# A change to a kernel

A Trainium2 kernel in raw Bass. Each change is traced through the code before it is run; then its result is given, and at the end why.

## The inputs

From the reference program:

~~~python
kernel_name = 'mk_adaln_d1_jaxref_r4_8b40f5'
~~~

The reference program's inputs, by name, type and shape:

~~~text
L0_attn_x: float32 [4, 1024, 256]
L0_attn_Wq: float32 [256, 256]
L0_attn_bq: float32 [256]
L0_attn_Wk: float32 [256, 256]
L0_attn_bk: float32 [256]
L0_attn_Wv: float32 [256, 256]
L0_attn_bv: float32 [256]
L0_ffn_gate_w: float32 [256, 8]
L0_ffn_dense_1_w: float32 [8, 1024, 256]
L0_ffn_dense_1_b: float32 [8, 1024]
L0_ffn_dense_2_w: float32 [8, 256, 512]
L0_ffn_dense_2_b: float32 [8, 256]
L0_c: float32 [4, 256]
L0_wmod: float32 [256, 1536]
~~~

## The kernel

This version passes the check below. Parts that the changes do not touch are left out, as marked.

~~~python
import math
from contextlib import ExitStack
import numpy as np
import concourse.bass as bass
from concourse import mybir
ALU = mybir.AluOpType
ACT = mybir.ActivationFunctionType
F32 = mybir.dt.float32
BF16 = mybir.dt.bfloat16
FP16 = mybir.dt.float16
I32 = mybir.dt.int32
U32 = mybir.dt.uint32
AX_X = mybir.AxisListType.X
P = 128
BATCH, SEQ, D = 4, 1024, 256
TOKENS = BATCH * SEQ
KD = D // P
EXPERTS, HID = 8, 512
KF = HID // P
TOP_K = 2
BLK = 512
NBLK = TOKENS // BLK
TPB = BLK // P
TILES = TOKENS // P
PAIRS = TOKENS * TOP_K
PCOLS = PAIRS // P
SUB = 2
MT = SUB * P
BIG = PAIRS // MT
SMALL = EXPERTS - 1
MOE_TILES = BIG + SMALL
SLOT_COLS = SUB * BIG + SMALL
ROW = 2 * D + 4
OUT_ROWS = TOKENS + SUB * P
EPS_UNIT, EPS_LN = 1e-8, 1e-5
ALPHA, LIMIT = 1.702, 9.0
KEY, VAL, QRY = 0, 1, 2
SX, SW, SH = 8.0, 64.0, 16.0
SUP = SX * SW
GLU_TOP = LIMIT / (1.0 + math.exp(-ALPHA * LIMIT))
XG = 6
# ... lines 42 to 48 stand in the diff
HI, LO = 0, 1
SPLIT = ((HI, HI), (LO, HI), (HI, LO))
WCH = 1024
RE, IM = 0, 1
def subs(t):
    return 1 if t in NARROW else SUB
def rows_to(t):
    return sum(subs(i) for i in range(t))
def col_of(t):
    return SUB * BIG + NARROW.index(t) if t in NARROW else rows_to(t) - sum(n < t for n in NARROW)
def moved(t, ring, first=0):
    return 16 * sum(subs(i) for i in range(first + (t - first) % ring, t + 1, ring))
def psum_plan():
    items = []
    for t in range(-1, NBLK + 2):
        if t + 1 < NBLK:
            items += [("z", t + 1, i) for i in range(6)]
        if t == -1:
            items += [("ny", 0, 0), ("lo", 0, 0)]
        elif t == 0:
            items += [("pre", 0, 0), ("ny", 1, 0), ("row", 0, 0), *(("lo", 1, i) for i in range(4))]
            continue
        elif t < NBLK:
            items.append(("lo", t + 1, 0))
            if t + 1 < NBLK:
                items.append(("ny", t + 1, 0))
        if t < NBLK:
            items.append(("lo", t + 1, 1))
# ... lines 77 to 80 left out
        if t < NBLK:
            items.append(("lo", t + 1, 2))
        if 0 <= t < NBLK:
            items.append(("row", t, 0))
        if t < NBLK:
            items.append(("lo", t + 1, 3))
    return {item: n for n, item in enumerate(items)}, items
def adaln_moe_kernel(nc, x, wqkv, bqkv, gate_w, w1, b1, w2, b2, c_t, wmod, dft, idft, ident, tri, iota, ramp, out):
# ... lines 89 to 97 left out
    with ExitStack() as ctx:
        def sb(name, shape, dt=F32):
            return ctx.enter_context(nc.sbuf_tensor(name, shape, dt))
        def sem(name):
            return ctx.enter_context(nc.semaphore(name))
        def sems(name, n):
            return [sem(f"{name}{i}") for i in range(n)]
        w1_sb = sb("w1_sb", [P, 2, EXPERTS * KD * 2 * HID], FP16)
        w_stage = sb("w_stage", [P, 2, WCH])
        ident_sb = sb("ident_sb", [P, P])
        ident_h = sb("ident_h", [P, P], FP16)
        ident_sw = sb("ident_sw", [P, P])
        ident_neg = sb("ident_neg", [P, P], FP16)
# ... lines 111 to 144 left out
        h2_parts = carve(TPB * D).bitcast(FP16).rearrange("p (j a d) -> p j a d", j=TPB, a=2)
# ... lines 146 to 151 left out
        gate_h = carve(KD * EXPERTS).bitcast(FP16).rearrange("p (a k e) -> p a k e", a=2, k=KD)
# ... lines 153 to 166 left out
        warm = sq.rearrange("p c r n -> p (c r n)")[:, 0:(P + BLK) // 2].bitcast(FP16)
# ... lines 168 to 178 left out
        w2_sb = carve(EXPERTS * KF * D).bitcast(FP16).rearrange("p (a n) -> p a n", a=2)
        xg_raw = carve(XG * SUB * ROW)
        xg = xg_raw.bitcast(FP16).rearrange("p (s u d) -> p s u d", s=XG, u=SUB)
        xg_rows = xg_raw.bitcast(I32).rearrange("p (s u d) -> p s u d", s=XG, u=SUB)
        xg_t = carve(2 * SUB * D).bitcast(FP16).rearrange("p (s c n) -> p s c n", s=2, c=2 * KD)
        gs = carve(SUB * HID).rearrange("p (f n) -> p f n", f=KF)
        vv = carve(2 * SUB * HID).rearrange("p (s f n) -> p s f n", s=2, f=KF)
        hid = carve(2 * SUB * HID).bitcast(FP16).rearrange("p (s a f n) -> p s a f n", s=2, a=2, f=KF)
# ... lines 187 to 195 left out
        te_word = carve(SIX + 1).bitcast(I32)
# ... lines 197 to 201 left out
        tile_e = carve(TE)
        words = carve(SIX + 1)
# ... lines 204 to 208 left out
        hi_hot = carve(SLOT_COLS * PCOLS // 2).bitcast(FP16).rearrange("p (i c) -> p i c", c=PCOLS)
        hi_val = carve(SLOT_COLS * PCOLS // 2).bitcast(FP16).rearrange("p (i c) -> p i c", c=PCOLS)
        PARTS = 4
        PC = PCOLS // PARTS
        in_part = carve(PCOLS // 2).bitcast(FP16)
# ... lines 214 to 217 left out
        lo_hot = carve(P * PCOLS // 2).bitcast(FP16).rearrange("p (i c) -> p i c", c=PCOLS)
        ramp_sb = carve((P + 1) * PCOLS // 2).bitcast(FP16)
# ... lines 220 to 233 left out
        lo16 = carve(PCOLS // 2).bitcast(FP16)
        hi16 = carve(PCOLS // 2).bitcast(FP16)
        small = carve(14 * EXPERTS).rearrange("p (a e) -> p a e", e=EXPERTS)
        base_b = carve(EXPERTS // 2).bitcast(BF16)
        odd_e, room = carve(SMALL), carve(1)
        odd_at = carve(SMALL * EXPERTS).rearrange("p (i e) -> p i e", e=EXPERTS)
# ... lines 240 to 243 left out
        ps = ctx.enter_context(nc.psum_tensor("ps", [P, 8, 512], F32))
        TP, OUT, ROT0 = 0, 2, 4
        def rot(item):
            return ps[:, ROT0 + place[item] % ROT, :]
# ... lines 248 to 265 left out
        (route, w_exp, perm_mm, tiles_ready, w_sub, top_max, top_idx, ramp_in, early_ready, base_ready, late_ready,
         late_mm, rank_mm, lo_made, hi_made, row_made, first_tp, first_x, warm_set) = (
            sem(n) for n in ("route w_exp perm_mm tiles_ready w_sub top_max top_idx ramp_in early_ready base_ready "
# ... lines 269 to 274 left out
        w_lo = sems("w_lo", 2)
        lo_mm, w_hi, gate_split, h2_hi, h2_lo, hid_hi, y_mid = (sem(n) for n in (
            "lo_mm w_hi gate_split h2_hi h2_lo hid_hi y_mid").split())
# ... lines 278 to 286 left out
        def bank_free(e, item):
            n = place[item] - ROT
            if n >= 0:
                kind, t, i = order[n]
                s, v = {"z": (z_ready, 6 * t + i + 1), "ny": (ny_out, 2 * t + 2), "pre": (ny_done, t + 1),
                        "lo": (w_lo[i % 4 // 2], 2 * t + i % 2 + 1),
# ... lines 293 to 295 left out
        W_CHUNKS = W1_CHUNKS + EXPERTS * KF * D // WCH
# ... lines 297 to 300 left out
        def staged(n):
            return w_extra[:, n % 2, :] if stage_of(n) >= 2 else w_stage[:, n % 2, :]
        def arrivals(n):
            return n // 2 + 1 if n < 18 else {9: 1, 10: 10, 11: 2}[n // 2]
        def load_weights(sp, n):
            if n in (18, 19):
                sp.wait_ge(prod_ready, 2 * NBLK)
            elif n >= 20:
                sp.wait_ge(w_lo[n % 2], 2 * (n // 2 - 1))
            elif n >= 2:
                sp.wait_ge(w_lo[n % 2], 2 * (n // 2))
            at = (n if n < W1_CHUNKS else W2_ORDER[n - W1_CHUNKS]) * WCH
            src = (w1 if n < W1_CHUNKS else w2)[:, at:at + WCH]
            sp.dma_start(staged(n), src).then_inc(w_in[stage_of(n)], 16)
        def parts_of(n):
            if n < W1_CHUNKS:
                return [w1_sb[:, a, n * WCH:(n + 1) * WCH] for a in (HI, LO)]
            at = W2_ORDER[n - W1_CHUNKS] * WCH
            return [w2_sb[:, a, at:at + WCH] for a in (HI, LO)]
        @block.sync
        def _(sp):
# ... lines 322 to 375 left out
            for t in range(2, MOE_TILES):
                sp.wait_ge(gathered[t % XG], moved(t, XG))
                sp.wait_ge(up_v, 2 * (t - 1))
                for u in range(subs(t)):
                    sp.dma_start_transpose(xg_t[:, t % 2, :, u * P:(u + 1) * P], xg[:, t % XG, u, 0:2 * D]
                                           ).then_inc(xgt[t % 2], 16)
            for t in range(MOE_TILES - 2, MOE_TILES):
                sp.wait_ge(scattered[t % 2], moved(t, 2))
        @block.tensor
        def _(pe):
            def keep_warm(n, w, cols, bank):
                for _ in range(n):
                    pe.matmul(ps[:, bank, :], w, cols, start=True, stop=True)
            def transform_weights():
                pe.wait_ge(wraw_in, 32)
                for c in range(3):
                    for kd in range(KD):
                        for ke in range(KD):
                            mm = pe.matmul(ps[:, c * KD + kd, 0:NF], wraw[:, c, ke, kd * P:(kd + 1) * P],
# ... lines 395 to 397 left out
            def bias_products():
                pe.wait_ge(bq_in, 32)
                for r in range(3):
                    for ke in range(KD):
                        lhs = dft_sb[:, ke, r * P:(r + 1) * P] if r < 2 else alt_rep
                        mm = pe.matmul(ps[:, 6, 3 * r:3 * r + 3], lhs, bq_sb[:, ke, :],
                                       start=(ke == 0), stop=(ke == KD - 1))
                mm.then_inc(pe_setup, 1)
            def scale_columns():
                pe.wait_ge(sca_in, 16)
                pe.wait_ge(silu_done, 1)
                for w in range(2):
                    for kd in range(KD):
                        for ke in range(KD):
                            at = w * D + kd * P
                            mm = pe.matmul(ps[:, 7, (w * KD + kd) * BATCH:(w * KD + kd + 1) * BATCH],
# ... lines 414 to 416 left out
            def modulation_rows():
                pe.wait_ge(wmod_in, 16)
                for half in range(2):
                    for ke in range(KD):
                        mm = pe.matmul(ps[0:BATCH, OUT + half, :], c_silu[:, ke, :],
# ... lines 422 to 424 left out
            def transpose_rows(src, t, done):
                for k in range(KD):
                    for j in range(TPB):
                        mm = pe.transpose(ps[:, TP + k, j * P:(j + 1) * P], src[:, j, k * P:(k + 1) * P],
# ... lines 429 to 473 left out
            def gate_rows(t):
                pe.wait_ge(h2_lo, t + 1)
                pe.wait_ge(ht_ready, KD * min(t + 4, NBLK))
                for k in range(KD):
                    bank = ps[:, TP + k, :].bitcast(FP16)
                    for a in (HI, LO):
                        for j in range(TPB):
                            mm = pe.transpose(bank[:, a * BLK + j * P:a * BLK + (j + 1) * P],
                                              h2_parts[:, j, a, k * P:(k + 1) * P], ident_h[:])
                    mm.then_inc(tp2_done, 1)
            def gate(t):
                pe.wait_ge(h2t_ready, KD * (t + 1))
                bank_free(pe, ("gate", t, 0))
                for j in range(TPB):
                    n = 0
                    for k in range(KD):
                        cols = h_t[:, k, :].bitcast(FP16)
                        for xa, wa in SPLIT:
                            mm = pe.matmul(rot(("gate", t, 0))[:, j * EXPERTS:(j + 1) * EXPERTS],
                                           cols[:, xa * BLK + j * P:xa * BLK + (j + 1) * P], gate_h[:, wa, k, :],
                                           start=(n == 0), stop=(n == 3 * KD - 1))
                            n += 1
                mm.then_inc(gate_mm, 1)
            def low_piece(t, i):
                if t == 0:
                    pe.wait_ge(gate_split, 4)
                n, at = 2 * t + i // 2, (i % 2) * BLK
                pe.wait_ge(w_hi, n + 1)
                bank_free(pe, ("lo", t, i))
# ... lines 503 to 514 stand in the diff
            def nyquist_row(t):
                pe.wait_ge(ny_done, t + 1)
                bank_free(pe, ("row", t, 0))
                for j in range(TPB):
                    mm = pe.transpose(rot(("row", t, 0))[0:1, j * P:(j + 1) * P], ny_g[:, j:j + 1], ident_sb[:])
                mm.then_inc(row_mm, 1)
            def inverse(t):
                if t == 0:
                    pe.wait_ge(mod_copied, 2)
                if t >= 1:
                    pe.wait_ge(x2_ready, t)
                for j in range(TPB):
                    cols = ps[:, OUT + j // 2, (j % 2) * D:(j % 2 + 1) * D]
# ... lines 528 to 545 left out
            def rank_all():
                pe.wait_ge(w_lo[1], 2 * NBLK + 2)
                pe.wait_ge(base_ready, 1)
                bank = rot(("lo", NBLK, 3)).rearrange("p (e c) -> p e c", e=EXPERTS)
                for at, n, hot, before in ((0, C1, picked, ahead), (C1, C2, picked2, ahead2)):
                    cols = bank[:, :, at:at + n]
# ... lines 552 to 556 left out
            def last_rows(h):
                pe.wait_ge(l_lo, h + 1)
                for k in range(KD):
                    bank = ps[:, TP + k, :].bitcast(FP16)
                    for a in (HI, LO):
                        for j in (2 * h, 2 * h + 1):
                            mm = pe.transpose(bank[:, a * BLK + j * P:a * BLK + (j + 1) * P],
                                              h2_parts[:, j, a, k * P:(k + 1) * P], ident_h[:])
                    mm.then_inc(l_tp, 1)
            def last_gate(h):
                pe.wait_ge(l_ht, KD * (h + 1))
                bank_free(pe, ("gate", LAST, 0))
                for j in (2 * h, 2 * h + 1):
                    n = 0
                    for k in range(KD):
                        cols = h_t[:, k, :].bitcast(FP16)
# ... lines 573 to 578 left out
            def place_pairs():
                pe.wait_ge(l_x2, 2)
                for c in range(PCOLS):
# ... lines 582 to 585 left out
                    mm = pe.matmul(ps[:, OUT, q * P:q * P + SLOT_COLS], lo_hot[:, :, c], hi_val[:, :, c],
# ... lines 587 to 589 left out
            keep_warm(18, warm[:, 0:P], warm[:, P:], 3)
            transform_weights()
            for t in range(-1, NBLK):
                if t == -1:
                    project(0)
                    keep_warm(3, warm[:, 0:P], warm[:, P:], 6)
# ... lines 596 to 624 left out
                if t >= 2:
                    gate(t - 2)
                low_piece(t + 1, 2)
                if t >= 0:
                    nyquist_row(t)
                low_piece(t + 1, 3)
                if t >= 0:
                    inverse(t)
            gate_rows(LAST - 1)
            gate(LAST - 1)
# ... lines 635 to 650 stand in the diff
                                          ident_h[:])
                mm.then_inc(first_tp, 1)
            def up(t, s, e, landed, between=None, wide=MT):
                if landed is None:
                    pe.wait_ge(first_x, t + 1)
                else:
                    pe.wait_ge(xgt[s], landed)
                for half in range(2):
                    for a, freed, done in ((0, gs_ready, up_g), (1, v_ready, up_v)):
                        if not isinstance(t, int) or t >= 1:
                            pe.wait_ge(freed, 2 * t + half - 1)
                        for f in (2 * half, 2 * half + 1):
                            n = 0
                            for k in range(KD):
                                for wa in (HI, LO):
                                    w = w1_sb[:, wa, bass.ds(e * (KD * 2 * HID) + (k * 2 + a) * HID + f * P, P)]
                                    for xa in (HI, LO)[:2 - wa]:
                                        mm = pe.matmul(ps[:, GV + 2 * half + a, (f % 2) * MT:(f % 2) * MT + wide], w,
                                                       xg_t[:, s, xa * KD + k, 0:wide],
# ... lines 670 to 674 left out
            def down(t, s, e, used, parts=SUB):
# ... lines 676 to 678 left out
                for u in range(parts):
                    n = 0
                    for k in range(KF):
                        for wa in (HI, LO):
                            w = w2_sb[:, wa, bass.ds(e * (KF * D) + k * D, D)]
                            for xa in (HI, LO)[:2 - wa]:
                                mm = pe.matmul(ps[:, YB + s, u * D:(u + 1) * D], hid[:, s, xa, k, u * P:(u + 1) * P], w,
                                               start=(n == 0), stop=(n == 3 * KF - 1))
                                n += 1
                mm.then_inc(down_done, 1)
            def experts(n):
                word = pe.value_load(te_word[0:1, bass.ds(n, 1)], min_val=0, max_val=8 ** (XG + 1) - 1)
                return [word >> (3 * m) & 7 for m in range(XG + 1)]
            def six_turns(n, first=False):
                e = experts(n)
                for m in range(XG):
                    t, k = XG * n + m, m + 1
                    arrived = EVEN * n + min(k // 2 * SUB, EVEN) if k % 2 == 0 else ODD * n + k // 2 * SUB
# ... lines 697 to 705 stand in the diff
            for i in range(2):
                pe.wait_ge(w_lo[i], W_CHUNKS)
            six_turns(0, first=True)
            with pe.Fori(1, ROUNDS) as n:
                six_turns(n)
            for t in range(XG * ROUNDS, MOE_TILES):
                if t % XG == 0:
# ... lines 713 to 718 stand in the diff
            nc.scalar.dma_start(c_sb, c_t).then_inc(c_in, 16)
            nc.scalar.dma_start(dft_sb, dft[:, :, 0:NF]).then_inc(wraw_in, 16)
            nc.scalar.dma_start(ident_sb[:], ident).then_inc(ident_in, 16)
            nc.scalar.dma_start(alt_rep, tri[:, 3, :]).then_inc(bq_in, 16)
            nc.scalar.dma_start(bq_sb, bqkv).then_inc(bq_in, 16)
            nc.scalar.dma_start(idft_sb, idft).then_inc(const_in, 16)
            nc.scalar.dma_start(gate_sb, gate_w).then_inc(const_in, 16)
            nc.scalar.dma_start(tri_sb, tri[:, 0:2, :]).then_inc(const_in, 16)
            nc.scalar.dma_start(iota_all[:], iota).then_inc(iota_in, 16)
            act.wait_ge(c_in, 16)
            nc.scalar.activation(c_sig, c_sb, ACT.Sigmoid).then_inc(sig_done, 1)
            def weight_in(n):
                act.wait_ge(pe_setup, n + 1)
                nc.scalar.activation(w_spec[:, n // KD, n % KD, :], ps[:, n, 0:NF], ACT.Copy).then_inc(act_setup, 1)
            def scales_in():
                act.wait_ge(sca_mm, 1)
                nc.scalar.activation(sca_t.rearrange("p w k b -> p (w k b)"), ps[:, 7, 0:4 * BATCH],
                                     ACT.Copy).then_inc(sca_copied, 1)
            def bias_in_columns():
                act.wait_ge(pe_setup, 7)
                nc.scalar.activation(bias_f, ps[:, 6, 0:9], ACT.Copy).then_inc(act_setup, 1)
            def modulation_rows():
                for half in range(2):
                    act.wait_ge(mod_mm, half + 1)
                    nc.scalar.activation(mod_rows[:, 2 * half:2 * half + 2, :],
                                         ps[0:BATCH, OUT + half, :].rearrange("b (m d) -> b m d", m=2),
# ... lines 745 to 757 left out
            def spectra(t):
# ... lines 759 to 761 left out
                for k in range(KD):
# ... lines 763 to 767 left out
                    nc.scalar.activation(h_t[:, k, :], ps[:, TP + k, :], ACT.Identity,
# ... lines 769 to 806 left out
            def gate_rows(t):
                for k in range(KD):
# ... lines 809 to 811 left out
                    nc.scalar.activation(h_t[:, k, :].bitcast(FP16), ps[:, TP + k, :].bitcast(FP16),
                                         ACT.Copy).then_inc(h2t_ready, 1)
            def gate(t):
                act.wait_ge(gate_mm, t + 1)
                nc.scalar.activation(gates[:, t * TPB:(t + 1) * TPB, :],
                                     rot(("gate", t, 0))[:, 0:TPB * EXPERTS].rearrange("p (j e) -> p j e", j=TPB),
                                     ACT.Copy, scale=1.0 / (SX * SW)).then_inc(gate_ready, 1)
            def residual(t):
# ... lines 820 to 822 left out
                nc.scalar.activation(x2, ps[:, OUT:OUT + 2, :].rearrange("p a (j d) -> p (a j) d", d=D),
                                     ACT.Copy).then_inc(x2_ready, 1)
            def split_rows(t):
# ... lines 826 to 831 left out
                nc.scalar.activation(h2_parts[:, :, HI, :], x2, ACT.Copy).then_inc(h2_hi, 1)
            def split_weights(n):
# ... lines 834 to 838 left out
                nc.scalar.activation(parts_of(n)[HI], staged(n), ACT.Copy, scale=SW).then_inc(w_hi, 1)
            def low_piece(t, i):
# ... lines 841 to 843 left out
                nc.scalar.activation(parts_of(2 * t + i // 2)[LO][:, (i % 2) * BLK:(i % 2 + 1) * BLK],
                                     rot(("lo", t, i)), ACT.Copy).then_inc(w_lo[i // 2], 1)
            def low_weights(t):
                act.wait_ge(g_ready, 2 * NBLK)
                for i in range(4):
                    act.wait_ge(lo_mm, 4 * t + i + 1)
                    nc.scalar.activation(parts_of(2 * t + i // 2)[LO][:, (i % 2) * BLK:(i % 2 + 1) * BLK],
                                         ps[:, TP + i % 2, :], ACT.Copy).then_inc(w_lo[i // 2], 1)
            def last_residual(h):
                act.wait_ge(l_idft if h == 0 else idft_done, 1 if h == 0 else NBLK)
                act.wait_ge(nymm, NBLK)
                nc.scalar.activation(x_last[:, 2 * h:2 * h + 2, :],
                                     ps[:, OUT + h, :].rearrange("p (j d) -> p j d", d=D), ACT.Copy).then_inc(l_x2, 1)
# ... lines 857 to 860 left out
            def last_split(h):
# ... lines 862 to 864 left out
                nc.scalar.activation(h2_parts[:, 2 * h:2 * h + 2, HI, :], x2[:, 2 * h:2 * h + 2, :],
                                     ACT.Copy).then_inc(l_hi, 1)
            def last_rows(h):
                for k in range(KD):
                    act.wait_ge(l_tp, KD * h + k + 1)
                    both = [v.bitcast(FP16).rearrange("p (a n) -> p a n", a=2)[:, :, h * 2 * P:(h + 1) * 2 * P]
                            for v in (h_t[:, k, :], ps[:, TP + k, :])]
                    nc.scalar.activation(both[0], both[1], ACT.Copy).then_inc(l_ht, 1)
            def last_gate(h):
                act.wait_ge(l_gate, h + 1)
                at = LAST * TPB + 2 * h
                cols = rot(("gate", LAST, 0))[:, 2 * h * EXPERTS:(2 * h + 2) * EXPERTS]
                nc.scalar.activation(gates[:, at:at + 2, :], cols.rearrange("p (j e) -> p j e", j=2),
                                     ACT.Copy, scale=1.0 / (SX * SW)).then_inc(l_gates, 1)
# ... lines 879 to 885 stand in the diff
                act.wait_ge(g_ready, 2 * (t + 1))
                nc.scalar.activation(prod[0:1, 0, IM, 0:BLK], rot(("row", t, 0))[0:1, :], ACT.Copy).then_inc(row_ready, 1)
            weight_in(0)
            project(0)
            weight_in(1)
            normal_rows(0)
            for n in (2, 3):
                weight_in(n)
            scales_in()
            for n in (4, 5):
# ... lines 896 to 959 left out
            gate(LAST - 1)
            for h in range(2):
                last_rows(h)
                last_gate(h)
            for n in (20, 21):
                split_weights(n)
            act.wait_ge(w_sub, 1)
            nc.scalar.activation(pw_tmp[:, 1, :], pw_tmp[:, 0, :], ACT.Exp).then_inc(w_exp, 1)
            low_weights(9)
            nc.scalar.activation(pcol1[:, 1:2], pcol1[:, 0:1], ACT.Gelu_apprx_sigmoid)
# ... lines 970 to 975 stand in the diff
                    if half == 0 and (not isinstance(t, int) or t >= 1):
                        act.wait_ge(h_ready, t)
                    for f in range(2):
                        ins = nc.scalar.activation(gs[:, 2 * half + f, 0:wide], ps[:, 4 + 2 * half, f * MT:f * MT + wide],
                                                   ACT.Gelu_apprx_sigmoid, scale=1.0 / SUP,
                                                   bias=b1_t[:, bass.ds(e, 1), 0, 2 * half + f])
                    ins.then_inc(gs_ready, 1)
                    if half == 0 and between is not None:
                        between()
            def high(t, s, wide=MT):
                act.wait_ge(h_ready, t + 1)
                if not isinstance(t, int) or t >= 2:
                    act.wait_ge(down_done, t - 1)
                nc.scalar.activation(hid[:, s, HI, :, 0:wide], vv[:, s, :, 0:wide], ACT.Copy,
                                     scale=SH / SUP).then_inc(hid_hi, 1)
            def experts(n):
                word = act.value_load(te_word[0:1, bass.ds(n, 1)], min_val=0, max_val=8 ** (XG + 1) - 1)
                return [word >> (3 * m) & 7 for m in range(XG + 1)]
            def six_turns(n):
                e = experts(n)
                for m in range(XG):
# ... lines 997 to 1003 stand in the diff
            gate_half(0, e[0], between=lambda: first_rows(1), wide=P)
            high(0, 0, wide=P)
            six_turns(0)
            with act.Fori(1, ROUNDS) as n:
                six_turns(n)
            for t in range(XG * ROUNDS, MOE_TILES - 1):
                if t % XG == 0:
                    e = experts(t // XG)
                gate_half(t + 1, e[t % XG + 1], wide=P * subs(t + 1))
                high(t + 1, (t + 1) % 2, wide=P * subs(t + 1))
        @block.vector
        def _(dve):
            V = nc.vector
            V.memset(warm, 0.0).then_inc(warm_set, 1)
            V.memset(eps_col, EPS_LN)
            V.memset(ny_run[:, 0:1], 0.0)
            V.memset(z[:, 0, :, IM, BLK:NB], 0.0).then_inc(ny_zero, 1)
            dve.wait_ge(sig_done, 1)
            V.tensor_tensor(c_silu, c_sb, c_sig, ALU.mult).then_inc(silu_done, 1)
            dve.wait_ge(silu_done, 1)
            def gate_parts():
                dve.wait_ge(ident_in, 16)
                dve.wait_ge(const_in, 48)
                V.tensor_tensor(tri_b[:, 0, :], tri_sb[:, 0, :], ident_sb[:], ALU.subtract)
                V.tensor_copy(tri_b[:, 1, :], tri_sb[:, 1, :])
                V.tensor_copy(ident_h[:], ident_sb[:]).then_inc(gate_split, 1)
                V.tensor_scalar(ident_sw[:], ident_sb[:], SW, None, ALU.mult).then_inc(gate_split, 1)
                V.tensor_scalar(ident_neg[:], ident_sb[:], -1.0, None, ALU.mult).then_inc(gate_split, 1)
                V.tensor_scalar(gate_sb, gate_sb, SW, None, ALU.mult).then_inc(gate_split, 1)
                dve.wait_ge(gate_split, 4)
                V.tensor_copy(gate_h[:, HI], gate_sb).then_inc(gate_split, 1)
                dve.wait_ge(gate_split, 5)
                V.tensor_tensor(gate_h[:, LO], gate_sb, gate_h[:, HI], ALU.subtract).then_inc(gate_split, 1)
# ... lines 1037 to 1073 left out
            def bind(t):
# ... lines 1075 to 1110 left out
                V.tensor_tensor_scan(s_run[:, s, RE, :], prod[:, 0, RE, 0:BLK], prod[:, 1, IM, 0:BLK],
                                     0.0 if first else s_run[:, 1 - s, RE, BLK - 1:BLK],
                                     ALU.add, ALU.subtract).then_inc(scan_ready, 1)
# ... lines 1114 to 1116 left out
            def unbind(t):
# ... lines 1118 to 1126 left out
                V.tensor_tensor(prod[:, 0, IM, 0:BLK], prod[:, 1, RE, 0:BLK], prod[:, 0, IM, 0:BLK], ALU.subtract).then_inc(g_ready, 1)
# ... lines 1128 to 1130 left out
            def low_rows(t):
                dve.wait_ge(h2_hi, t + 1)
                V.tensor_tensor(h2_parts[:, :, LO, :], x2, h2_parts[:, :, HI, :], ALU.subtract).then_inc(h2_lo, 1)
# ... lines 1134 to 1155 left out
            def last_ln2(h):
# ... lines 1157 to 1159 left out
                for j in (2 * h, 2 * h + 1):
                    V.scalar_tensor_tensor(out=x2[:, j, :], in0=x_last[:, j, :], scalar=mv[:, 1, j, 0:1],
                                           in1=mod_bc[:, b, 2, :], op0=ALU.subtract, op1=ALU.mult).then_inc(l_mid, 1)
# ... lines 1163 to 1167 left out
            def last_low(h):
                dve.wait_ge(l_hi, h + 1)
                V.tensor_tensor(h2_parts[:, 2 * h:2 * h + 2, LO, :], x2[:, 2 * h:2 * h + 2, :],
                                h2_parts[:, 2 * h:2 * h + 2, HI, :], ALU.subtract).then_inc(l_lo, 1)
            steps = [0]
            def done(*group):
                for ins in group:
                    ins.then_inc(route, 1)
                steps[0] += len(group)
                dve.wait_ge(route, steps[0])
# ... lines 1178 to 1199 left out
            def ln2_rows(t):
# ... lines 1201 to 1204 left out
                for j in range(TPB):
                    V.scalar_tensor_tensor(out=x2[:, j, :], in0=x2[:, j, :], scalar=mv[:, 1, j, 0:1],
                                           in1=mod_bc[:, b, 2, :], op0=ALU.subtract, op1=ALU.mult).then_inc(h2_mid, 1)
# ... lines 1208 to 1249 left out
            done(V.tensor_scalar(in_part, ramp_c, pcol1[:, 0:1], None, ALU.add),
                 V.tensor_scalar(part_at, iota_sb[:, 0:PARTS], float(P * PC // TOP_K), None, ALU.mult),
                 V.tensor_scalar(near_part.rearrange("p (q h) -> p q h", h=2),
                                 iota_sb[:, 0:PARTS].unsqueeze(2).to_broadcast([P, PARTS, 2]),
                                 float(P * PC // TOP_K), None, ALU.mult))
# ... lines 1255 to 1259 left out
            V.tensor_tensor(pw_tmp[:, 0, :], best[:, :, 1], best[:, :, 0], ALU.subtract).then_inc(w_sub, 1)
# ... lines 1261 to 1265 left out
            done(V.tensor_scalar(count.bitcast(I32), rot(("row", LAST, 0))[:, 0:EXPERTS], float(P - 1), None, ALU.add))
# ... lines 1267 to 1272 left out
            done(V.tensor_tensor(small[:, 7:9, :], small[:, 5:7, :], small[:, 3:5, :], ALU.subtract))
            V.tensor_scalar(base_b, first, float(P), None, ALU.mult).then_inc(base_ready, 1)
            done(V.tensor_scalar(room, upto[:, EXPERTS - 1:EXPERTS], float(SUB * BIG), None, ALU.max))
            done(V.scalar_tensor_tensor(out=lift_e, in0=before, scalar=room, in1=upto, op0=ALU.add, op1=ALU.subtract))
            done(V.scalar_tensor_tensor(out=lift_e, in0=before, scalar=float(SMALL), in1=lift_e, op0=ALU.is_lt,
                                        op1=ALU.mult), V.tensor_scalar(from_e, upto, float(P), None, ALU.mult))
            done(V.tensor_tensor(at_e, lift_e, upto, ALU.add), V.memset(pw_row, 0.0))
            done(V.tensor_scalar(lift_e, lift_e, float(P), None, ALU.mult), V.tensor_tensor(at_e, at_e, odd_f, ALU.mult))
# ... lines 1281 to 1284 left out
            V.tensor_tensor(pw_row[:, :, 1], pw_tmp[:, 1, :], pw_row[:, :, 0], ALU.subtract).then_inc(pw_ready, 1)
            dve.wait_ge(rank_mm, 1)
            counts = rot(("lo", NBLK, 3)).rearrange("p (e c) -> p e c", e=EXPERTS)
# ... lines 1288 to 1294 left out
            done(V.tensor_reduce(rank, sel, AX_X, ALU.add))
# ... lines 1296 to 1298 left out
            done(V.scalar_tensor_tensor(out=lo16, in0=hi16, scalar=-float(P), in1=rank, op0=ALU.mult, op1=ALU.add))
# ... lines 1300 to 1302 left out
            for q in range(PARTS):
                part = slice(q * PC, (q + 1) * PC)
                wide = [P, SLOT_COLS, PC]
                low_hot(q * PC, (q + 1) * PC)
                V.tensor_tensor(hi_hot[:, :, part], ramp_i[:, 0:SLOT_COLS, part],
                                hi16[:, part].unsqueeze(1).to_broadcast(wide), ALU.is_equal).then_inc(hi_made, 1)
                dve.wait_ge(hi_made, q + 1)
                V.tensor_tensor(hi_val[:, :, part], hi_hot[:, :, part],
                                in_part[:, part].unsqueeze(1).to_broadcast(wide), ALU.mult).then_inc(row_made, 1)
            rounds = tile_e.rearrange("p (n m) -> p n m", m=XG)
            spots_at = iota_sb[:, SUB * BIG:SLOT_COLS].unsqueeze(2)
            small_shape = [P, SMALL, EXPERTS]
            done(V.tensor_tensor(te_cmp, iota_sb[:, 0:SLOT_COLS].unsqueeze(2).to_broadcast([P, SLOT_COLS, EXPERTS]),
                                 upto.unsqueeze(1).to_broadcast([P, SLOT_COLS, EXPERTS]), ALU.is_ge),
                 V.tensor_tensor(odd_at, spots_at.to_broadcast(small_shape), at_e.unsqueeze(1).to_broadcast(small_shape),
                                 ALU.is_equal), V.memset(tile_e, 0.0))
# ... lines 1319 to 1325 stand in the diff
            dve.wait_ge(perm_mm, 1)
            quarters = ps[:, OUT, :].rearrange("p (q i) -> p q i", q=PARTS)
            halves = ps[:, OUT, :].rearrange("p (x i) -> p x i", x=2 * PARTS)[:, :, 0:SUB]
            wide = [P, PARTS, SLOT_COLS]
            near = [P, 2 * PARTS, SUB]
            done(V.scalar_tensor_tensor(out=near_at, in0=halves, scalar=1.0,
                                        in1=near_part.unsqueeze(2).to_broadcast(near), op0=ALU.is_ge,
                                        op1=ALU.mult),
                 V.tensor_scalar(near_k, halves, float(P * PC // TOP_K + 1), None, ALU.is_ge))
            done(V.tensor_tensor(near_at, near_at, halves, ALU.add),
                 V.tensor_reduce(near_second, near_k.rearrange("p (q h) i -> p (h i) q", q=PARTS), AX_X, ALU.add))
            done(V.tensor_reduce(near_perm, near_at.rearrange("p (q h) i -> p (h i) q", q=PARTS), AX_X, ALU.add))
# ... lines 1338 to 1343 stand in the diff
                 V.tensor_scalar(placed_k, spots, float(P * PC // TOP_K + 1), None, ALU.is_ge))
            done(V.tensor_tensor(placed, placed, spots, ALU.add),
                 V.tensor_reduce(second, placed_k.rearrange("p q i -> p i q"), AX_X, ALU.add))
            done(V.tensor_reduce(perm[:, 0, :], placed.rearrange("p q i -> p i q"), AX_X, ALU.add))
# ... lines 1348 to 1368 stand in the diff
                                   op0=ALU.add, op1=ALU.add).then_inc(tiles_ready, 1)
            dve.wait_ge(tiles_ready, 4)
# ... lines 1371 to 1381 stand in the diff
                for half in range(2):
                    dve.wait_ge(up_v, 2 * t + half + 1)
                    for f in range(2):
                        ins = V.tensor_scalar(vv[:, s, 2 * half + f, 0:wide], ps[:, 5 + 2 * half, f * MT:f * MT + wide],
                                              b1_t[:, bass.ds(e, 1), 1, 2 * half + f], (LIMIT + 1.0) * SUP,
                                              ALU.add, ALU.min)
                    ins.then_inc(v_ready, 1)
                dve.wait_ge(gs_ready, 2 * t + 2)
                V.tensor_scalar(gs[:, :, 0:wide], gs[:, :, 0:wide], GLU_TOP, None, ALU.min).then_inc(gs_clip, 1)
                dve.wait_ge(gs_clip, t + 1)
                dve.wait_ge(v_ready, 2 * t + 2)
                V.scalar_tensor_tensor(out=vv[:, s, :, 0:wide], in0=vv[:, s, :, 0:wide], scalar=(1.0 - LIMIT) * SUP,
                                       in1=gs[:, :, 0:wide], op0=ALU.max, op1=ALU.mult).then_inc(h_ready, 1)
            def low(t, s, wide=MT):
                dve.wait_ge(hid_hi, t + 1)
                V.scalar_tensor_tensor(out=hid[:, s, LO, :, 0:wide], in0=vv[:, s, :, 0:wide], scalar=SH / SUP,
                                       in1=hid[:, s, HI, :, 0:wide], op0=ALU.mult, op1=ALU.subtract).then_inc(hid_ready, 1)
            def rows_out(t, s, q, e, free, col, at, parts=SUB):
# ... lines 1400 to 1405 left out
                for u in range(parts):
                    V.scalar_tensor_tensor(out=y_sb[:, s, u, :], in0=ps[:, 2 + s, u * D:(u + 1) * D],
                                           scalar=1.0 / (SH * SW), in1=b2_bc[:, bass.ds(e * D, D)],
                                           op0=ALU.mult, op1=ALU.add).then_inc(y_mid, 1)
                for u in range(parts):
                    dve.wait_ge(pw_set, at + u + 1)
                    dve.wait_ge(y_mid, at + u + 1)
                    V.scalar_tensor_tensor(out=y_sb[:, s, u, :], in0=y_sb[:, s, u, :], scalar=pw_now[:, s, u:u + 1],
                                           in1=gains[:, q, u, :], op0=ALU.mult, op1=ALU.mult).then_inc(y_ready, 1)
            def experts(n):
                word = dve.value_load(te_word[0:1, bass.ds(n, 1)], min_val=0, max_val=8 ** (XG + 1) - 1)
                return [word >> (3 * m) & 7 for m in range(XG + 1)]
            def six_turns(n, first=False):
                e = experts(n)
# ... lines 1420 to 1430 stand in the diff
            six_turns(0, first=True)
            with dve.Fori(1, ROUNDS) as n:
                six_turns(n)
            for t in range(XG * ROUNDS, MOE_TILES):
                if t % XG == 0:
# ... lines 1436 to 1443 stand in the diff
            G = nc.gpsimd
            def low_rows(t):
                pool.wait_ge(h2_hi, t + 1)
                G.tensor_tensor(h2_parts[:, :, LO, :], x2, h2_parts[:, :, HI, :], ALU.subtract).then_inc(h2_lo, 1)
            for t in range(NBLK):
                s, b = t % 2, t // 2
                if t >= 2:
                    pool.wait_ge(all_ready, t + 1)
                    low_rows(t - 2)
                if t >= 1:
# ... lines 1454 to 1486 left out
                    pool.wait_ge(scattered[1 - t % 2], moved(t - 1, 2))
                G.indirect_dma_start(out=out,
                                     out_offset=bass.IndirectOffsetOnAxis(ap=scatter_idx[:, at:at + 1], axis=0),
                                     in_=y_sb[:, t % 2, u, :], in_offset=None, compute_op=ALU.add
                                     ).then_inc(scattered[t % 2], 16)
            pool.wait_ge(tiles_ready, 1)
            pool.wait_ge(pw_out, 16)
            pool.wait_ge(gb_out, 16 * BATCH)
            pool.wait_ge(spare_out, 16)
            pool.wait_ge(x2_out, 16 * NBLK)
# ... lines 1497 to 1503 stand in the diff
                    gather(t, u)
            pool.wait_ge(tiles_ready, 4)
            for t in range(MOE_TILES):
                for u in range(subs(t)):
                    scatter(t, u)
                if t + XG < MOE_TILES:
                    for u in range(subs(t + XG)):
                        gather(t + XG, u)
def constants():
    f32 = np.float32
# ... lines 1514 to 1563 left out
~~~

## The check

Each version is built for the chip and then run in the instruction-level simulator with its race detector on. The run must end, and the outputs must be finite and agree with the reference within bounds. A version can fail by a data race, a semaphore race, a deadlock, NaN or inf, wrong values, a read of memory that it has not written, or a refusal by the build. The simulator fills memory that was never written with NaN and refuses most reads of bytes that still belong to an earlier tile. The race detector takes semaphore waits and drains, with what follows from them, as order. Queue order serves between TensorE's matmuls and transposes, except in the row-tile case below; on another engine it does not order a compute instruction's write after an earlier compute instruction's read, whatever the distance. It also counts as data races, when nothing orders them, two engines on one PSUM bank and 32-partition quadrant, reads included; two matmuls from different row tiles of one tiling mode into one bank and quadrant; and two Pool instructions in which different Q7 cores both read or both write the same 16 partitions, the cores being counted from each operand's start partition. A wait on an engine's compute instruction covers its earlier compute instructions. Most reads of SBUF or PSUM bytes last written under another tensor's name are refused, padding included.

## Change 1, to the kernel above

~~~diff
--- before.py
+++ after.py
@@ -42,7 +42,8 @@
 SIX = MOE_TILES // XG
 TE = XG * (SIX + 2)
 ROUNDS = BIG // XG
-NARROW = (0, 6, 12, 18, 24, 30, 38)
+NARROW = (0, 6, 12, 18, 24, 37, 38)
+FEW = NARROW.index(37)
 EVEN, ODD = 2 * SUB + 1, 3 * SUB
 AROUND = EVEN + ODD
 SO_FAR = [0] + [1 + SUB * m for m in range(XG)]
@@ -503,12 +504,14 @@
                 pe.matmul(rot(("lo", t, i)), ident_sw[:], staged(n)[:, at:at + BLK], start=True, stop=False)
                 pe.matmul(rot(("lo", t, i)), ident_neg[:], parts_of(n)[HI][:, at:at + BLK],
                           start=False, stop=True).then_inc(lo_mm, 1)
-            def low_weights(t):
-                for i in range(4):
+            def low_weights(t, pieces=range(4)):
+                for i in pieces:
                     n, at = 2 * t + i // 2, (i % 2) * BLK
                     pe.wait_ge(w_hi, n + 1)
                     if i >= 2:
                         pe.wait_ge(w_lo[0], 2 * t + i - 1)
+                    else:
+                        pe.wait_ge(w_lo[1], 2 * t + i - 1)
                     pe.matmul(ps[:, TP + i % 2, :], ident_sw[:], staged(n)[:, at:at + BLK], start=True, stop=False)
                     pe.matmul(ps[:, TP + i % 2, :], ident_neg[:], parts_of(n)[HI][:, at:at + BLK],
                               start=False, stop=True).then_inc(lo_mm, 1)
@@ -635,16 +638,19 @@
             for h in range(2):
                 last_rows(h)
                 last_gate(h)
+            low_weights(9, (0, 1))
             rank_totals()
             rank_all()
-            low_weights(9)
+            low_weights(9, (2, 3))
+            low_weights(10)
             place_pairs()
-            pe.wait_ge(w_lo[1], 2 * 10)
-            low_weights(10)
+            low_weights(11)
             YB, GV = 2, 4
             def first_rows(t):
                 pe.wait_ge(gathered[t], 16 * subs(t))
-                bank = ps[:, 3 - t, :].bitcast(FP16)
+                if t == 1:
+                    pe.wait_ge(w_lo[1], W_CHUNKS)
+                bank = ps[:, 3 - 2 * t, :].bitcast(FP16)
                 for u in range(subs(t)):
                     for c in range(2 * KD):
                         mm = pe.transpose(bank[:, c * MT + u * P:c * MT + (u + 1) * P], xg[:, t, u, c * P:(c + 1) * P],
@@ -697,9 +703,8 @@
                     up(t + 1, k % 2, e[k], None if first and m == 0 else 16 * arrived, wide=MT if k < XG else P)
                     down(t, m % 2, e[m], None if first and m < 2 else AROUND * n + (SO_FAR[m - 1] if m else -SUB),
                          parts=SUB if m else 1)
-            pe.wait_ge(tiles_ready, 4)
+            pe.wait_ge(tiles_ready, 2)
             e = experts(0)
-            keep_warm(8, ident_h[:], w1_sb[:, HI, 0:BLK], GV + 1)
             first_rows(0)
             keep_warm(3, ident_h[:], w1_sb[:, HI, 0:BLK], GV + 1)
             up(0, 0, e[0], None, between=lambda: first_rows(1), wide=P)
@@ -713,6 +718,8 @@
                     e = experts(t // XG)
                 if t + 1 < MOE_TILES:
                     up(t + 1, (t + 1) % 2, e[t % XG + 1], moved(t + 1, 2, 2), wide=P * subs(t + 1))
+                if t == MOE_TILES - 1:
+                    keep_warm(8, ident_h[:], w1_sb[:, HI, 0:BLK], TP)
                 down(t, t % 2, e[t % XG], rows_to(t - 1), parts=subs(t))
         @block.scalar
         def _(act):
@@ -879,7 +886,7 @@
             def first_rows(t):
                 act.wait_ge(first_tp, t + 1)
                 n = P * subs(t)
-                nc.scalar.activation(xg_t[:, t, :, 0:n], ps[:, 3 - t, :].bitcast(FP16).rearrange(
+                nc.scalar.activation(xg_t[:, t, :, 0:n], ps[:, 3 - 2 * t, :].bitcast(FP16).rearrange(
                     "p (c n) -> p c n", c=2 * KD)[:, :, 0:n], ACT.Copy).then_inc(first_x, 1)
             def nyquist_row(t):
                 act.wait_ge(row_mm, t + 1)
@@ -970,6 +977,7 @@
             low_weights(10)
             for n in (22, 23):
                 split_weights(n)
+            low_weights(11)
             def gate_half(t, e, between=None, wide=MT):
                 for half in range(2):
                     act.wait_ge(up_g, 2 * t + half + 1)
@@ -997,7 +1005,7 @@
                     t, wide = XG * n + m, MT if m + 1 < XG else P
                     gate_half(t + 1, e[m + 1], wide=wide)
                     high(t + 1, (m + 1) % 2, wide=wide)
-            act.wait_ge(tiles_ready, 4)
+            act.wait_ge(tiles_ready, 2)
             act.wait_ge(bias_in, 16 * 2)
             e = experts(0)
             first_rows(0)
@@ -1319,7 +1327,7 @@
             done(V.tensor_tensor(odd_at, odd_at, iota_sb[:, 0:EXPERTS].unsqueeze(1).to_broadcast(small_shape), ALU.mult),
                  V.tensor_reduce(col_e, te_cmp, AX_X, ALU.add))
             wide_e = col_e[:, 0:SUB * BIG].rearrange("p (i u) -> p i u", u=SUB)[:, :, 0]
-            loop_e = wide_e[:, 0:(XG - 1) * SIX].rearrange("p (n m) -> p n m", m=XG - 1)
+            loop_e = wide_e[:, 0:(XG - 1) * ROUNDS].rearrange("p (n m) -> p n m", m=XG - 1)
             few_e = col_e[:, SUB * BIG:SLOT_COLS]
             done(*[V.tensor_scalar(spare[:, u:u + 1], pcol, float(TOKENS + u * P + 1), None, ALU.add)
                    for u in range(SUB)])
@@ -1338,6 +1346,20 @@
             done(V.scalar_tensor_tensor(out=near_perm, in0=near_second, scalar=-float(P * PC // TOP_K), in1=near_perm,
                                         op0=ALU.mult, op1=ALU.add))
             V.tensor_scalar(near_idx, near_perm, -1.0, 0.0, ALU.add, ALU.max).then_inc(tiles_ready, 1)
+            done(V.tensor_reduce(odd_e, odd_at, AX_X, ALU.add),
+                 V.tensor_scalar(rounds[:, 0:ROUNDS, 1:XG], loop_e, float(EXPERTS - 1), None, ALU.min),
+                 V.tensor_scalar(tile_e[:, XG * ROUNDS:NARROW[FEW]], wide_e[:, (XG - 1) * ROUNDS:],
+                                 float(EXPERTS - 1), None, ALU.min),
+                 V.scalar_tensor_tensor(out=few_e, in0=few_e, scalar=float(EXPERTS), in1=few_e, op0=ALU.is_lt,
+                                        op1=ALU.mult))
+            done(V.tensor_tensor(rounds[:, 0:ROUNDS, 0], few_e[:, 0:FEW], odd_e[:, 0:FEW], ALU.add),
+                 V.tensor_tensor(tile_e[:, NARROW[FEW]:MOE_TILES], few_e[:, FEW:], odd_e[:, FEW:], ALU.add))
+            done(V.tensor_copy(words, rounds[:, 0:SIX + 1, 0]))
+            for m in range(1, XG):
+                done(V.scalar_tensor_tensor(out=words, in0=rounds[:, 0:SIX + 1, m], scalar=float(8 ** m), in1=words,
+                                            op0=ALU.mult, op1=ALU.add))
+            V.scalar_tensor_tensor(out=te_word, in0=rounds[:, 1:SIX + 2, 0], scalar=float(8 ** XG), in1=words,
+                                   op0=ALU.mult, op1=ALU.add).then_inc(tiles_ready, 1)
             spots = quarters[:, :, 0:SLOT_COLS]
             done(V.scalar_tensor_tensor(out=placed, in0=spots, scalar=1.0, in1=part_at.unsqueeze(2).to_broadcast(wide),
                                         op0=ALU.is_ge, op1=ALU.mult),
@@ -1348,21 +1370,6 @@
             done(V.scalar_tensor_tensor(out=perm[:, 1, :], in0=second, scalar=-float(P * PC // TOP_K),
                                         in1=perm[:, 0, :], op0=ALU.mult, op1=ALU.add))
             V.tensor_scalar(gather_idx, perm[:, 1, :], -1.0, 0.0, ALU.add, ALU.max).then_inc(tiles_ready, 1)
-            done(V.tensor_reduce(odd_e, odd_at, AX_X, ALU.add),
-                 V.tensor_scalar(rounds[:, 0:SIX, 1:XG], loop_e, float(EXPERTS - 1), None, ALU.min),
-                 V.tensor_scalar(rounds[:, SIX, 0:BIG - (XG - 1) * SIX], wide_e[:, (XG - 1) * SIX:],
-                                 float(EXPERTS - 1), None, ALU.min),
-                 V.scalar_tensor_tensor(out=few_e, in0=few_e, scalar=float(EXPERTS), in1=few_e, op0=ALU.is_lt,
-                                        op1=ALU.mult))
-            done(V.tensor_tensor(rounds[:, 0:SIX, 0], few_e[:, 0:SIX], odd_e[:, 0:SIX], ALU.add),
-                 V.tensor_tensor(rounds[:, SIX, MOE_TILES - 1 - XG * SIX:MOE_TILES - XG * SIX], few_e[:, SIX:],
-                                 odd_e[:, SIX:], ALU.add))
-            done(V.tensor_copy(words, rounds[:, 0:SIX + 1, 0]))
-            for m in range(1, XG):
-                done(V.scalar_tensor_tensor(out=words, in0=rounds[:, 0:SIX + 1, m], scalar=float(8 ** m), in1=words,
-                                            op0=ALU.mult, op1=ALU.add))
-            V.scalar_tensor_tensor(out=te_word, in0=rounds[:, 1:SIX + 2, 0], scalar=float(8 ** XG), in1=words,
-                                   op0=ALU.mult, op1=ALU.add).then_inc(tiles_ready, 1)
             done(*[V.tensor_scalar(perm[:, 2, u::SUB], perm[:, 1, u::SUB], 0.0, spare[:, u:u + 1],
                                    ALU.is_equal, ALU.mult) for u in range(SUB)])
             V.scalar_tensor_tensor(out=scatter_idx, in0=perm[:, 1, :], scalar=-1.0, in1=perm[:, 2, :],
@@ -1371,11 +1378,6 @@
             dve.wait_ge(bias_in, 16 * 2)
             V.tensor_scalar(b1_t[:, :, 1, :], b1_t[:, :, 1, :], 1.0, SUP, ALU.add, ALU.mult).then_inc(b1_ready, 1)
             dve.wait_ge(b1_ready, 1)
-            for n in (22, 23):
-                dve.wait_ge(w_hi, n + 1)
-                hi, lo = parts_of(n)
-                V.scalar_tensor_tensor(out=lo, in0=staged(n), scalar=SW, in1=hi,
-                                       op0=ALU.mult, op1=ALU.subtract).then_inc(w_lo[n % 2], 2)
             flat = xg_raw.rearrange("p (s u d) -> p s u d", s=XG, u=SUB)
             gains, weights = flat[:, :, :, D:2 * D], flat[:, :, :, 2 * D:2 * D + 2]
             def hidden(t, s, e, wide=MT):
@@ -1420,11 +1422,14 @@
                 for m in range(XG):
                     t, s, wide = XG * n + m, m % 2, MT if m + 1 < XG else P
                     hidden(t + 1, 1 - s, e[m + 1], wide=wide)
+                    if m == XG - 2:
+                        low(t + 1, 1 - s, wide=wide)
                     free = ODD * n + m // 2 * SUB if s else EVEN * n + max(m // 2 * SUB - 1, 0)
                     rows_out(t, s, m, e[m], None if first and m < 2 else 16 * free,
                              SUB * (XG - 1) * n + SUB * (m - 1) if m else SUB * BIG + n,
                              AROUND * n + SO_FAR[m], parts=SUB if m else 1)
-                    low(t + 1, 1 - s, wide=wide)
+                    if m != XG - 2:
+                        low(t + 1, 1 - s, wide=wide)
             e = experts(0)
             hidden(0, 0, e[0], wide=P)
             low(0, 0, wide=P)
@@ -1436,8 +1441,11 @@
                     e = experts(t // XG)
                 if t + 1 < MOE_TILES:
                     hidden(t + 1, (t + 1) % 2, e[t % XG + 1], wide=P * subs(t + 1))
+                ahead_of = t + 1 < MOE_TILES and t + 2 in NARROW + (MOE_TILES,)
+                if ahead_of:
+                    low(t + 1, (t + 1) % 2, wide=P * subs(t + 1))
                 rows_out(t, t % 2, t % XG, e[t % XG], moved(t - 2, 2), col_of(t), rows_to(t), parts=subs(t))
-                if t + 1 < MOE_TILES:
+                if t + 1 < MOE_TILES and not ahead_of:
                     low(t + 1, (t + 1) % 2, wide=P * subs(t + 1))
         @block.gpsimd
         def _(pool):
@@ -1497,7 +1505,7 @@
             pool.wait_ge(h2_out, 16 * NBLK)
             for t in range(XG):
                 if t == 2:
-                    pool.wait_ge(tiles_ready, 2)
+                    pool.wait_ge(tiles_ready, 3)
                 if t >= 3:
                     pool.wait_ge(up_g, t - 2)
                 for u in range(subs(t)):
~~~

### Trace

1. The hunks in order.
- NARROW becomes (0,6,12,18,24,37,38) and FEW = 5. This moves `subs`, `rows_to`, `col_of` and `moved`.
- PE `low_weights` takes a `pieces` argument and gains a `w_lo[1]` wait.
- PE issues low_weights(9) in two halves around the ranking, then 10, `place_pairs`, 11.
- `first_rows(t)` moves to bank `3 - 2 * t`, with a `w_lo[1]` wait at t = 1.
- PE and ACT wait for `tiles_ready` 2 instead of 4. One warm-up goes and one on bank TP is added before the last `down`.
- ACT gains low_weights(11), and the DVE block for chunks 22 and 23 goes.
- The DVE computes `te_word` earlier, with slices cut at ROUNDS and FEW.
- `low` moves ahead of `rows_out` at m = 4 and before narrow or final tiles.
- Pool waits for `tiles_ready` 3 at t = 2.

2. Constants: BIG = 8192/256 = 32, MOE_TILES = 39, SIX = 6, ROUNDS = 32//6 = 5, SLOT_COLS = 71, XG = 6, EVEN = 5, ODD = 6, AROUND = 11. `six_turns` therefore runs n = 0..4, tiles 0..29, and also prepares tile 30. The straight code starts at t = 30. rows_to(30) = 60 - 5 = 55 = 11*5, so the row counts join. col_of(30) = 55 - 5 = 50 = 2*25, the first column of the 26th wide tile.

3. Does the `low_weights` order guard banks 0 and 1? At t = 9, i = 0 waits w_lo[1] >= 17 and i = 1 waits for 18. Low pieces 0..8 give 18, so both can pass. `last_gate(1)` has already waited `l_ht` 4, which covers ACT's reads of `last_rows`. For t = 10, i = 0 waits for 19, which is t = 9's i = 2 copy out of the same bank, and i = 1 waits for 20, its i = 3. Pieces 2 and 3 wait w_lo[0] at 2t+1 and 2t+2. Each bank is drained before it is rewritten.

4. Is there a cycle? `load_weights(22)` waits w_lo[0] >= 20, reached after t = 9. ACT runs low_weights(9), then 10, then splits 22 and 23, then 11. PE issues 9, 10, `place_pairs`, 11. Low 10 no longer waits behind `place_pairs`, and low 11 follows w_hi 23 and 24. ACT's Exp precedes its low 9, so the DVE ranking can proceed. The removed DVE block gave w_lo[n % 2] 2 each. ACT's low_weights(11) gives the same two per semaphore, ending at 24. No cycle appears.

5. Does first_rows(1) in bank 1 collide? Low 11's i = 3 is the last use, and `pe.wait_ge(w_lo[1], W_CHUNKS)` = 24 waits for ACT's copy. The move leaves bank 2 to the DVE's `quarters`. `down(0)` is its next writer and needs the DVE's hidden rows, made later in the DVE program. Bank 3 at t = 0 held `last_residual` data, read before `l_x2`. The added warm-up writes bank 0, read last by low 11's i = 2 before w_lo[0] = 24. These close.

6. Do the new `tiles_ready` values match? The order of increments is `near_idx` 1, `te_word` 2, `gather_idx` 3, `scatter_idx` 4. PE and ACT need `te_word`, and Pool's t = 2 gather needs `gather_idx`. All match. Whether carved buffers written earlier by ACT alias late DVE scratch lies in omitted lines.

7. Are the expert words right? `rounds[:, 0:5, 1:6]` takes 25 wide tiles, `tile_e[:, 30:37]` takes wide_e 25..31 (seven), few_e 0..4 go to tiles 0,6,..24 and few_e 5,6 to 37,38. In the packed words, e[6] at n = 4 is rounds[5,0] = tile 30. The indices fit TE = 48 and SIX + 2 = 8.

8. Can `low` before `rows_out` block? At m = 4, low(t+1) needs `hid_hi` t+2. ACT's high(t+1) waits down_done >= t, which is down(t-1), already issued by PE before up(t+2). `down(t)` waits for rows of t-2, already written out. It does not block.

9. How does tile 30 cross from loop to tail? In `six_turns` at n = 4, m = 5, k = 6, PE issues `up(t + 1, k % 2, e[k], ..., 16 * arrived, wide=MT if k < XG else P)` with t + 1 = 30 and wide = 128. ACT uses `wide = MT if m + 1 < XG else P`, and the DVE's `hidden` and `low` do the same. Tile 30 is no longer in NARROW, so subs(30) = 2. The tail then calls `down(30, ..., parts=subs(30))`, which reads hid columns 128..255 in slot 0. Nobody wrote those for tile 30, so they hold tile 28's hidden values. 128 rows get another tile's product, and these are scattered with tile 30's weights.

10. What does the wait before that `up` cover? `arrived = EVEN * n + min(k // 2 * SUB, EVEN)` = 20 + min(6, 5) = 25, so PE waits xgt[0] >= 400. SP issues, for every tile from 2 on, `for u in range(subs(t)): sp.dma_start_transpose(...).then_inc(xgt[t % 2], 16)`. Even tiles 2..28 are 14 with four narrow, so 28 - 4 = 24, or 384. Tile 30 now adds two DMAs, ending at 416. Before the change it added one, ending at 400.

11. Can different increments meet 400? Both transposes follow one pair of SP waits, up_v >= 58 and `gathered`, with nothing between them. The Trainium skill's DMA page says completion is not FIFO per issuing engine, and that with two DMAs in flight on one semaphore a wait can be filled by the later one's completions. The second transpose may supply part of the 16 that PE takes for the first, so `xg_t` columns 0..127 may be read before they land. A full tile elsewhere, such as k = 4 at n = 0 (tile 4, wait 64), waits for every increment issued. At t = 32 the next even wait is moved(32,2,2) = 28*16, again complete. Only the wait for tile 30 falls between two DMAs in flight.

12. Weighing. Two faults come from one cause: the loop's last turn still treats tile 30 as narrow. The ambiguous wait of 400 comes first, at PE's up(30), and exists on every schedule in which both DMAs are outstanding. The stale columns in down(30) follow and would give finite wrong values if the wait were accepted. The forecast is a semaphore race, with wrong values as the close alternative.

Verdict before the run: it fails with a semaphore race (chance of passing: 3 in 100).

### Result

The version failed with a semaphore race.

~~~text
SemaphoreRace: PE (I-13685) waits for semaphore $228 xgt0 >= 400, which can be met by SP (I-274) (incremented it to 400) and also by SP (I-275) (incremented it to 416): on hardware the wait may pass after either.
~~~

## Trying a fix

Steps 9 to 11 found it: SP's I-274 and I-275 are tile 30's two transposes, raising xgt0 to 400 and 416, and PE's wait stops at 400. The tail sizes tiles by `subs`; entering it at tile 24, still narrow, on three engines mends wait and widths.

~~~diff
--- before.py
+++ after.py
@@ -712,7 +712,7 @@
                 pe.wait_ge(w_lo[i], W_CHUNKS)
             six_turns(0, first=True)
-            with pe.Fori(1, ROUNDS) as n:
+            with pe.Fori(1, ROUNDS - 1) as n:
                 six_turns(n)
-            for t in range(XG * ROUNDS, MOE_TILES):
+            for t in range(XG * (ROUNDS - 1), MOE_TILES):
                 if t % XG == 0:
                     e = experts(t // XG)
@@ -1013,7 +1013,7 @@
             high(0, 0, wide=P)
             six_turns(0)
-            with act.Fori(1, ROUNDS) as n:
+            with act.Fori(1, ROUNDS - 1) as n:
                 six_turns(n)
-            for t in range(XG * ROUNDS, MOE_TILES - 1):
+            for t in range(XG * (ROUNDS - 1), MOE_TILES - 1):
                 if t % XG == 0:
                     e = experts(t // XG)
@@ -1435,7 +1435,7 @@
             low(0, 0, wide=P)
             six_turns(0, first=True)
-            with dve.Fori(1, ROUNDS) as n:
+            with dve.Fori(1, ROUNDS - 1) as n:
                 six_turns(n)
-            for t in range(XG * ROUNDS, MOE_TILES):
+            for t in range(XG * (ROUNDS - 1), MOE_TILES):
                 if t % XG == 0:
                     e = experts(t // XG)
~~~

The loop ends by preparing narrow tile 24. The tail then prepares tile 30 with `moved(30, 2, 2)` = 416 and width 256 on all three engines. At tile 24 the joins agree: 44 rows, column 68, 20 even scatters. The packed words keep their ROUNDS slices. Remaining risks are a hidden alias from the earlier `te_word` work or a left-out line tied to the loop; both look smaller than the repaired fault. Chance of passing: 84 in 100.

The patched version passed the check.

The run confirms that the build, the race detector and the value bounds accept the tail from tile 24 (not run on a chip). The patch cures the fault: PE awaits every transpose of tile 30, and all engines use its full width. It gives up a rolled turn, tiles 24 to 29 now being straight code, and the change's early `low(29)`: the tail calls it after `rows_out(28)`, since 30 is not in `NARROW`. A separate static last turn of `six_turns` would serve only if it also took tile 30's width and its wait from `subs` and `moved`; as written, the turn would still wait for 400 at width 128.

## Why change 1 failed

For DMAs in flight on one semaphore, the rule is that an increment which a wait does not count must be ordered after the wait or after the increments that the wait counts. The second transpose of tile 30 is ordered after neither. The Trainium skill's DMA page gives the chip's side: DMAs in flight on one semaphore can fill a wait early, and completion is not FIFO per issuing engine, so a chip could read unlanded `xg_t` columns (not run). Before the change tile 30 was narrow: its one transpose was the last that the wait covered.

The trace in hindsight. The forecast was right, and steps 10 and 11 decided it. Step 9's second fault, `down` of tile 30 reading columns that the narrow turn never wrote, follows from the printed code but was not run. The patched version lacks it, because the tail prepares tile 30 at `P * subs(t + 1)` = 256.

Step 5 is false in "read last by low 11's i = 2 before w_lo[0] = 24": `w_lo[i // 2]` makes that copy raise `w_lo[1]`, to 23. The later waits for `W_CHUNKS` on both semaphores still cover it. Step 6 left buffer aliasing to omitted lines. The patched version keeps the code of steps 3 to 5 and passed.

To carry over. When a list of narrow tiles changes under a loop with closed-form semaphore counts, compare the loop's last prefetched tile with the list: its width, its DMA count and the awaited value must agree with what the issuing engine does for that tile.
